# Normalised multi-head cross-attention followed by a gated cell feed-forward with residual

A Trainium2 kernel in raw Bass, and a series of changes to it. Each change is traced through the code, then its result is given.

The kernel runs explicit instruction streams on SP, Pool, PE, ACT and DVE, ordered only by counting semaphores. A prologue loads and splits the inputs into high and low bf16 parts, normalises `x` in two halves and transposes the context in seven groups. A V phase of 17 turns of three key tiles then builds `V` and chunks 1 to 16 of head 0's `K`, with row maxima from 16 products of 408 columns per query tile. The main phase runs eight heads by two query halves, with scores in `sc`, maxima in `mxb`, sums in `acc` and all K, query and output products passing one at a time through the PSUM tensor `bank`. `bank_ready`, `bank_hi` and `bank_free` carry each use of `bank` from the PE through ACT, the DVE or both, and `yT` gathers the attention output.

## The inputs

The reference program's inputs, by name, type and shape:

~~~text
x: float32 [1, 1024, 128]
ctx_768: float32 [1, 6404, 96]
L0_xattn_Wq: float32 [128, 512]
L0_xattn_Wk: float32 [96, 512]
L0_xattn_Wv: float32 [96, 512]
L0_xattn_Wo: float32 [512, 128]
L0_xattn_bo: float32 [128]
L0_ffn_wf: float32 [128, 128]
L0_ffn_uf: float32 [128, 128]
L0_ffn_bf: float32 [128]
L0_ffn_wi: float32 [128, 128]
L0_ffn_ui: float32 [128, 128]
L0_ffn_bi: float32 [128]
L0_ffn_wc: float32 [128, 128]
L0_ffn_uc: float32 [128, 128]
L0_ffn_bc: float32 [128]
L0_ffn_wo: float32 [128, 128]
L0_ffn_uo: float32 [128, 128]
L0_ffn_bo: float32 [128]
L0_ffn_in_c: float32 [128]
~~~

## The kernel

This version passes the check below. Parts that the changes do not touch are left out, as marked.

~~~python
from contextlib import ExitStack
import numpy as np
import concourse.bass as bass
from concourse import mybir
F32 = mybir.dt.float32
BF16 = mybir.dt.bfloat16
ALU = mybir.AluOpType
ACT = mybir.ActivationFunctionType
AX = mybir.AxisListType
ds = bass.ds
P = 128
HEADS = 8
DH = 64
DM = 128
DC = 96
NQ = 1024
NKV = 6404
SCALE = DH ** -0.5
EPS = 1e-5
TILES = (NKV + P - 1) // P
WHOLE = NKV // P
LAST = NKV - WHOLE * P
UNROLL = 3
TURNS = TILES // UNROLL
CHUNK = UNROLL * P
QG = 512
QT = QG // P
HALVES = NQ // QG
VW = 2 * DH + 1
AUG = DC + 2
POOL_COLS = 320
KEYS = TILES * P
LAG = UNROLL
MAX_TURNS = TURNS - 1
MAX_KEYS = KEYS // MAX_TURNS
MX = MAX_TURNS * QT
MX_SLOTS = [(0,), (1,), (2, 3)]
CT = 8
GROUPS = -(-TILES // CT)
CTX_LOADS = [(0, 2 * CT), (2 * CT, 4 * CT), (4 * CT, WHOLE)]
LN_STEPS = 8
TWO_ONES = float(np.array([0x3F803F80], np.uint32).view(np.float32)[0])
# ... lines 43 to 51 left out
PRO_USES = [("QP", 0)] + [("K", i) for i in range(TURNS)] + [("QL", 0), ("QP", 1), ("QL", 1)]
TAIL_USES = [("Y", 0), ("OT", 0), ("Y", 1)]
BASE_0 = len(PRO_USES)
BASE_1 = BASE_0 + len(head_uses(True, False))
PER_HEAD = len(head_uses(False, False))
BASE_LAST = BASE_1 + (HEADS - 2) * PER_HEAD
BASE_TAIL = BASE_LAST + len(head_uses(False, True))
def build(nc, x, ctx_768, Wq, Wk, Wv, Wo, xbo, wf, uf, bf, wi, ui, bi, wc, uc, bc, wo, uo, fbo, in_c, out):
    stack = ExitStack()
    with stack:
        def sb(name, shape, dt):
            return stack.enter_context(nc.sbuf_tensor(name, shape, dt))
        def sem(name):
            return stack.enter_context(nc.semaphore(name))
        V = sb("V", [P, TILES * HEADS * VW], BF16)
        V4 = V[:, :].rearrange("p (t h c) -> p t h c", t=TILES, h=HEADS)
        K = sb("K", [P, 2 * KEYS], BF16)
# ... lines 69 to 128 left out
        sc = [stack.enter_context(nc.psum_tensor(f"sc{i}", [P, 512], F32)) for i in range(UNROLL)]
        mxb = [stack.enter_context(nc.psum_tensor(f"mxb{i}", [P, 512], F32)) for i in range(2)]
        acc = stack.enter_context(nc.psum_tensor("acc", [P, 2, 512], F32))
        bank = stack.enter_context(nc.psum_tensor("bank", [P, 512], F32))
# ... lines 133 to 160 left out
        v_ready = sem("v_ready")
        v_hi = sem("v_hi")
        v_lo_dve = sem("v_lo_dve")
        v_kept = sem("v_kept")
        v_lo_pool = sem("v_lo_pool")
        gate_step = sem("gate_step")
        y_start = sem("y_start")
        bank_ready = sem("bank_ready")
        bank_hi = sem("bank_hi")
        bank_free = sem("bank_free")
        mx_ready = sem("mx_ready")
        rows_ready = sem("rows_ready")
        rows_kept = sem("rows_kept")
# ... lines 174 to 195 left out
        def use(h, first, last, half, what):
            at = (0 if half == 0 else len(bank_uses(first, last, 0))) + bank_uses(first, last, half).index(what)
            return base(h, first, last) + at
        def k_use(h, first, i, kind):
            if kind in ("open", "last"):
                return use(h, first, False, 0, ("K", i))
            return use(h, first, False, 0, ("K", 1)) + (i - 1)
        def over_heads(eng, body):
            body(0, 0, True, False)
            with eng.Fori(0, (HEADS - 2) // 2) as pair:
                body(pair * 2 + 1, 1, False, False)
                body(pair * 2 + 2, 0, False, False)
            body(HEADS - 1, 1, False, True)
        block = stack.enter_context(nc.Block())
        @block.sync
        def _(sp):
            keys = ctx_768[0, 0:WHOLE * P].rearrange("(p t) c -> p t c", p=P)
            for n, n0, n1 in ((0, 0, QT), (1, QT, 2 * QT)):
                sp.dma_start(x_raw[:, n0:n1, :],
                             x[0].rearrange("(n p) d -> p n d", p=P)[:, n0:n1, :]).then_inc(load_x[n], 16)
                if n == 0:
                    sp.dma_start(Wk_raw, Wk).then_inc(load_wk, 16)
                    sp.dma_start(Wq_raw, Wq).then_inc(load_wq, 16)
            for n, (a, b) in enumerate(CTX_LOADS):
                if n > 0:
                    sp.dma_start(ctx_raw[:, a:b, :], keys[:, a:b, :]).then_inc(load_ctx[n], 16)
            sp.dma_start(ctx_raw[0:LAST, WHOLE, :], ctx_768[0, WHOLE * P:NKV]).then_inc(load_ctx[2], 16)
            sp.dma_start(ctx_raw[LAST:P, WHOLE, :], ctx_768[0, 0:P - LAST]).then_inc(load_ctx[2], 16)
            sp.dma_start(Wv_raw, Wv).then_inc(load_wv, 16)
            for a in range(2):
                sp.dma_start(Wo_raw[a * DH:(a + 1) * DH, :].rearrange("p (h c) -> p h c", h=HEADS),
                             Wo.rearrange("(h p) c -> p h c", p=DH)).then_inc(load_wv, 16)
            for n, w in enumerate([wf, wi, wc, uf, ui, uc, wo, uo]):
                sp.dma_start(gate_raw[:, n, :], w).then_inc(load_g, 16)
            for n, w in enumerate([bf, bi, bc]):
                sp.dma_start(cols[:, n:n + 1], w.rearrange("(p a) -> p a", a=1)).then_inc(load_g, 16)
            sp.dma_start(cols[:, 5:6], in_c.rearrange("(p a) -> p a", a=1)).then_inc(load_g, 16)
            sp.dma_start(cbc, in_c.rearrange("(a d) -> a d", a=1).broadcast_to([P, P])).then_inc(load_g, 16)
            sp.dma_start(cols[:, 3:4], fbo.rearrange("(p a) -> p a", a=1)).then_inc(load_bias, 16)
            sp.dma_start(cols[:, 4:5], xbo.rearrange("(p a) -> p a", a=1)).then_inc(load_bias, 16)
            sp.wait_ge(bank_free, use(HEADS - 2, False, False, 1, ("Y", 1)) + 1)
            sp.dma_start(x_late, x[0].rearrange("(n p) d -> p n d", p=P)).then_inc(load_late, 16)
            for half in range(HALVES):
                sp.wait_ge(res_done, half + 1)
                sp.dma_start(out[0].rearrange("(n p) d -> p n d", p=P)[:, half * QT:(half + 1) * QT, :],
                             res[:, half * QT:(half + 1) * QT, :]).then_inc(stored, 16)
            sp.wait_ge(stored, 16 * HALVES)
        @block.gpsimd
        def _(pool):
            def inverse_root(n0, n1, step, v):
                pool.wait_ge(step, v + 6)
                pool.wait_ge(power_ready, 1)
                pool.tensor_tensor(stat[:, 1, n0:n1], stat[:, 2, n0:n1], stat[:, 3, n0:n1],
                                   ALU.pow).then_inc(step, 1)
            pool.memset(stat[:, 3, :], -0.5).then_inc(power_ready, 1)
            pool.memset(ident[:, :], 0.0).then_inc(ident_ready, 1)
            pool.wait_ge(ident_ready, 1)
            nc.gpsimd.affine_select(out=ident[:, :], in_=ident[:, :], compare_op=ALU.not_equal, fill=1.0,
                                    base=0, pattern=[[-1, P]], channel_multiplier=1).then_inc(ident_ready, 1)
            pool.wait_ge(ident_ready, 2)
            pool.tensor_copy(identb[:, :], ident[:, :]).then_inc(ident_ready, 1)
            def context_low(g):
                a, b = g * CT * DC, min((g + 1) * CT, TILES) * DC
                pool.wait_ge(nat_hi_done, g + 1)
                pool.tensor_tensor(nat_lo[:, a:b], raw[:, a:b], nat_hi[:, a:b], ALU.subtract).then_inc(nat_lo_done, 1)
            context_low(0)
            inverse_root(0, QT, ln_step, 0)
            for g in range(1, 4):
                context_low(g)
            inverse_root(QT, 2 * QT, ln_step, LN_STEPS)
            for g in range(4, GROUPS):
                context_low(g)
            pool.wait_ge(w_hi, 4)
            pool.tensor_tensor(Wv_lo[:, :], Wv_raw, Wv_hi[:, :], ALU.subtract).then_inc(pool_w, 1)
            pool.tensor_tensor(Wo_lo[:, :], Wo_raw, Wo_hi[:, :], ALU.subtract).then_inc(pool_w, 1)
            pool.memset(yT[:, :], 0.0).then_inc(y_start, 1)
            pool.wait_ge(load_bias, 32)
            pool.wait_ge(y_start, 1)
            pool.tensor_scalar(yT[:, :], yT[:, :], cols[:, 4:5], None, ALU.add).then_inc(y_start, 1)
            def v_low(t, n, b, rows):
                pool.wait_ge(v_kept, n + 1)
                v = V[0:rows, ds(t * HEADS * VW, HEADS * VW)].rearrange("p (h c) -> p h c", h=HEADS)
                pool.tensor_tensor(v[:, :, DH + 1:VW], prob[0:rows, b, :].rearrange("p (h c) -> p h c", h=HEADS),
                                   v[:, :, 0:DH], ALU.subtract).then_inc(v_lo_pool, 1)
            with pool.Fori(0, TURNS - 1) as i:
                v_low(i * UNROLL + 1, i * 2, 1, P)
                v_low(i * UNROLL + 2, i * 2 + 1, 2, P)
            pool.memset(V4[:, 0:WHOLE, :, DH], 1.0).then_inc(ones_ready, 1)
            v_low(TILES - 2, 2 * TURNS - 2, 1, P)
            pool.wait_ge(v_lo_pool, 2 * TURNS - 1)
            v_low(TILES - 1, 2 * TURNS - 1, 2, LAST)
            def low_part(n, j):
                pool.wait_ge(p_ready, n + 1)
                hi = prob[:, j, :].bitcast(BF16).rearrange("p (q two) -> p q two", two=2)[:, :, 1]
                pool.tensor_tensor(prob_lo[:, j, 0:POOL_COLS], prob[:, j, 0:POOL_COLS], hi[:, 0:POOL_COLS],
                                   ALU.subtract).then_inc(lo_pool, 1)
# ... lines 292 to 297 left out
        def _(pe):
# ... lines 299 to 308 left out
            def x_turned(n):
                pe.wait_ge(ln_step, (n + 1) * LN_STEPS)
                if n > 0:
                    pe.wait_ge(xT_lo, n)
                for k in range(QT):
                    m = pe.transpose(acc[:, 0, k * P:(k + 1) * P], x_raw[:, n * QT + k, :], ident[:, :])
                m.then_inc(xT_ready, 1)
            def context_turned(g):
                for nat, kept, taken, banks, ready in ((nat_hi, nat_hi_done, cT_hi, (mxb[0], sc[2]), cT_hi_ready),
                                                       (nat_lo, nat_lo_done, cT_lo, (mxb[1], acc[:, 1, :]),
                                                        cT_lo_ready)):
                    b = banks[g % 2][:, :] if g % 2 == 0 or banks[0] is mxb[0] else banks[1]
                    pe.wait_ge(kept, g + 1)
                    if g >= 2:
                        pe.wait_ge(taken, g - 1)
                    for j in range(min(CT, TILES - g * CT)):
                        off = (g * CT + j) * DC
                        m = pe.transpose(b.bitcast(BF16)[0:DC, j * P:(j + 1) * P], nat[:, off:off + DC],
                                         identb[:, :])
                    m.then_inc(ready, 1)
# ... lines 329 to 336 left out
            def q_low_part(head, n):
                take_bank(n)
                pe.matmul(bank[0:DC, :], WkT[:, ds(head * DC, DC)], q_low[:, :], start=True,
                          stop=True).then_inc(bank_ready, 1)
            def k_part(head, i, n):
                take_bank(n)
                whi = WkD_hi[:, :, :, :].rearrange("p h a d -> p (h a d)")[:, ds(head * P, P)]
                wlo = WkD_lo[:, :, :, :].rearrange("p h a d -> p (h a d)")[:, ds(head * P, P)]
                chi = ctx_hi[0:DC, ds(i * CHUNK, CHUNK)]
                clo = ctx_lo[0:DC, ds(i * CHUNK, CHUNK)]
                pe.matmul(bank[:, 0:CHUNK], whi, chi, start=True, stop=False)
                pe.matmul(bank[:, 0:CHUNK], wlo, chi, start=False, stop=False)
                pe.matmul(bank[:, 0:CHUNK], whi, clo, start=False, stop=True).then_inc(bank_ready, 1)
            def max_product(par, half, i, qt, m):
                if m is not None:
                    pe.wait_ge(mx_taken, m - 1)
                q = half * QG + qt * P
                pe.matmul(mxb[qt % 2][:, 0:MAX_KEYS], qA[:, par, q:q + P],
                          K[:, ds(par * KEYS + i * MAX_KEYS, MAX_KEYS)], start=True, stop=True).then_inc(mx_ready, 1)
            def minus_max_rows(g):
                pe.wait_ge(mx_taken, (g + 1) * MX)
                pe.wait_ge(max_step, g * 3 + 3)
                for qt in range(QT):
                    m = pe.transpose(mxb[1][:, :].bitcast(BF16)[0:2, qt * P:(qt + 1) * P], neg_max2[:, qt, :],
                                     identb[:, :])
                m.then_inc(rows_ready, 1)
# ... lines 363 to 365 left out
            pe.wait_ge(wsplit, 2)
            pe.wait_ge(xT_lo, 1)
            q_part(0, 0, 0)
            context_turned(2)
            k_part(0, 0, 1)
            context_turned(3)
            x_turned(1)
            for g in range(4, GROUPS):
                context_turned(g)
            pe.wait_ge(load_g, 13 * 16)
            pe.wait_ge(wT_kept, 2)
            for n in range(5):
                b = sc[0] if n < 4 else sc[1]
                m = pe.transpose(b[:, (n % 4) * P:(n % 4 + 1) * P], gate_raw[:, [0, 1, 2, 6, 7][n], :], ident[:, :])
                if n >= 3:
                    m.then_inc(wT_ready, 1)
            pe.wait_ge(cT_hi, GROUPS)
            pe.wait_ge(cT_lo, GROUPS)
            pe.wait_ge(pool_w, 2)
            pe.wait_ge(wT_kept, 4)
            pe.wait_ge(gate_step, 4)
            def v_tile(i, j, first):
                if not first:
                    if j == 0:
                        pe.wait_ge(v_lo_dve, i)
                    else:
                        pe.wait_ge(v_kept, i * 2 + (j - 2))
                chi = ctx_hi[0:DC, ds((i * UNROLL + j) * P, P)]
                clo = ctx_lo[0:DC, ds((i * UNROLL + j) * P, P)]
                pe.matmul(sc[j][:, :], chi, Wv_hi[:, :], start=True, stop=False)
                pe.matmul(sc[j][:, :], chi, Wv_lo[:, :], start=False, stop=False)
                pe.matmul(sc[j][:, :], clo, Wv_hi[:, :], start=False, stop=True).then_inc(v_ready, 1)
            def v_turn(i, first, last):
                for j in range(UNROLL):
                    v_tile(i, j, first)
                    maxima = ((0, 1), (2,), (3,))[j]
                    for qt in maxima:
                        if qt == 1 and not last:
                            k_part(0, i + 2, i + 3)
                        if qt == 0:
                            pe.wait_ge(bank_free, i + 3)
                        max_product(0, 0, i, qt, None if first and qt < 2 else i * QT + qt)
            k_part(0, 1, 2)
            v_turn(0, True, False)
            with pe.Fori(1, TURNS - 2) as i:
                v_turn(i, False, False)
            v_turn(TURNS - 2, False, True)
            v_tile(TURNS - 1, 0, False)
            q_low_part(0, TURNS + 1)
            v_tile(TURNS - 1, 1, False)
            minus_max_rows(0)
            q_part(0, 1, TURNS + 2)
            v_tile(TURNS - 1, 2, False)
            q_low_part(0, TURNS + 3)
            def group_turn(h, par, half, first, last, i, kind):
                g = h * HALVES + half
                n0 = g * TILES + i * UNROLL
                npar, nhalf = (par, 1) if half == 0 else (1 - par, 0)
                start = first and half == 0 and kind == "open"
                q = slice(half * QG, (half + 1) * QG)
                def u(what):
                    return use(h, first, last, half, what)
                def maxima(qt):
                    max_product(npar, nhalf, i, qt, (g + 1) * MX + i * QT + qt)
                with_maxima = kind != "last" and not (last and half == 1)
                for j in range(UNROLL):
                    n = n0 + j
                    if not start:
                        pe.wait_ge(p_ready, n - 2)
                    if start and j == 0:
                        pe.wait_ge(v_lo_dve, TURNS)
                        pe.wait_ge(v_lo_pool, 2 * TURNS)
                        pe.wait_ge(ones_ready, 4)
                    tile = ds(par * KEYS + (i * UNROLL + j) * P, P)
                    pe.matmul(sc[j][:, :], K[:, tile], qA[:, par, q], start=True, stop=False)
                    if kind == "open" and j == 0:
                        pe.wait_ge(rows_kept, g + 1)
                    pe.matmul(sc[j][:, :], ctx_hi[0:AUG, ds((i * UNROLL + j) * P, P)], qB[0:AUG, par, q],
                              start=False, stop=True).then_inc(sc_ready, 1)
                    if kind == "last" and j == 0 and not (first and half == 0):
                        turn_heads(g, u(("OT", half)))
                    if kind == "last" and j == 2 and not (last and half == 1):
                        minus_max_rows(g + 1)
                    if not start:
                        hv, tv = h, (i - 1) * UNROLL + j
                        if kind == "open":
                            hv, tv = (h if half == 1 else h - 1), TILES - LAG + j
                        p_times_v(hv, tv, n - LAG, j, kind == "second" and j == 0, g)
                    if with_maxima and j < 2:
                        for qt in MX_SLOTS[j]:
                            maxima(qt)
                    if kind == "open" and j == 0 and not first:
                        out_product(h - 1, u(("Y", half)))
                    if j == 1 and half == 0 and not last:
                        k_part(h + 1, i, k_use(h, first, i, kind))
                    if kind == "open" and j == 2 and not last:
                        q_part(h + 1, half, u(("QP", half)))
                    if kind == "second" and j == 0 and not last:
                        q_low_part(h + 1, u(("QL", half)))
                    if with_maxima and j == 2:
                        for qt in MX_SLOTS[j]:
                            maxima(qt)
# ... lines 468 to 516 left out
            for half in range(HALVES):
# ... lines 518 to 523 left out
                for w, b in enumerate([sc[2][:, :], acc[:, 0, :], acc[:, 1, :]]):
                    if half == 0 and w == 1:
                        pe.wait_ge(acc_taken, HEADS * HALVES)
                    if half == 1:
                        pe.wait_ge(gate_done, w + 1)
                    pe.matmul(b, gateT[:, w, :], xn2T[:, s], start=True, stop=True).then_inc(gate_ready, 1)
            for half in range(HALVES):
                s = slice(half * QG, (half + 1) * QG)
                pe.matmul(sc[half][:, :], gateT[:, 3, :], xn2T[:, s], start=True, stop=False)
                pe.wait_ge(cell_step, 3 * (half + 1))
                pe.matmul(sc[half][:, :], gateT[:, 4, :], cT[:, s], start=False, stop=True).then_inc(o_ready, 1)
            for half in range(HALVES):
                pe.wait_ge(h_done, half + 1)
                for k in range(QT):
                    c = (half * QT + k) * P
                    m = pe.transpose(mxb[half][:, k * P:(k + 1) * P], hT[:, c:c + P], ident[:, :])
                m.then_inc(h_rows, 1)
        @block.scalar
        def _(act):
            keys = ctx_768[0, 0:WHOLE * P].rearrange("(p t) c -> p t c", p=P)
            a, b = CTX_LOADS[0]
            act.dma_start(ctx_raw[:, a:b, :], keys[:, a:b, :]).then_inc(load_ctx[0], 16)
            def context_split(g):
                a, b = g * CT, min((g + 1) * CT, TILES)
                n = min(g // 2, 2)
                act.wait_ge(load_ctx[n], 48 if n == 2 else 16)
                act.copy(nat_hi[:, a * DC:b * DC], raw[:, a * DC:b * DC]).then_inc(nat_hi_done, 1)
            def context_high(g):
                a, b = g * CT * P, min((g + 1) * CT, TILES) * P
                act.wait_ge(cT_hi_ready, g + 1)
                act.copy(ctx_hi[0:DC, a:b], [mxb[0], sc[2]][g % 2][:, :].bitcast(BF16)[0:DC, 0:b - a]
                         ).then_inc(cT_hi, 1)
            def x_high(n):
                act.wait_ge(xT_ready, n + 1)
                act.copy(xnT_hi[:, n * QG:(n + 1) * QG], acc[:, 0, :]).then_inc(xT_hi, 1)
            context_split(0)
            context_split(1)
            act.wait_ge(load_wk, 16)
            act.wait_ge(load_wq, 16)
            for w, hi in ((Wk_raw, WkD_hi), (Wq_raw, WqD_hi)):
                m = w.shape[0]
                act.copy(hi[0:m, :, :, :], w.rearrange("p (h a d) -> p h a d", h=HEADS, a=1)
                         .broadcast_to([m, HEADS, 2, DH])).then_inc(w_hi, 1)
            for n in range(2):
                act.wait_ge(wT_ready, n + 1)
                act.copy(WkT[0:DH, n * 4 * DC:(n + 1) * 4 * DC], sc[n][0:DH, 0:4 * DC]).then_inc(wT_kept, 1)
            context_high(0)
            x_high(0)
            context_split(2)
            context_high(1)
            context_split(3)
            def q_high(par, half, n, nb):
                act.wait_ge(bank_ready, n + 1)
                act.copy(qA[:, par, half * QG:(half + 1) * QG], bank[:, :]).then_inc(bank_hi, 1)
            def q_low_out(par, half, n):
                act.wait_ge(bank_ready, n + 1)
                act.copy(qB[0:DC, par, half * QG:(half + 1) * QG], bank[0:DC, :]).then_inc(bank_free, 1)
            def k_high(par, i, n):
                act.wait_ge(bank_ready, n + 1)
                act.copy(K[:, ds(par * KEYS + i * CHUNK, CHUNK)], bank[:, 0:CHUNK]).then_inc(bank_hi, 1)
            q_high(0, 0, 0, None)
            context_high(2)
            k_high(0, 0, 1)
            context_split(4)
            context_high(3)
            x_high(1)
            for g in (5, 6):
                context_split(g)
            act.wait_ge(load_wv, 48)
            act.copy(Wv_hi[:, :], Wv_raw).then_inc(w_hi, 1)
            act.copy(Wo_hi[:, :], Wo_raw).then_inc(w_hi, 1)
            for g in range(4, GROUPS):
                context_high(g)
            act.wait_ge(wT_ready, 3)
            act.copy(gateT[:, 0:4, :].rearrange("p a b -> p (a b)"), sc[0][:, :]).then_inc(wT_kept, 1)
            act.wait_ge(wT_ready, 4)
            act.copy(gateT[:, 4, :], sc[1][:, 0:P]).then_inc(wT_kept, 1)
            def v_high(t, n, b, rows):
                act.wait_ge(v_ready, t + 1)
                off = t * HEADS * VW
                dst = V[0:rows, ds(off, HEADS * VW)].rearrange("p (h c) -> p h c", h=HEADS)[:, :, 0:DH]
                act.copy(dst, sc[b][0:rows, :].rearrange("p (h c) -> p h c", h=HEADS)).then_inc(v_hi, 1)
                if b > 0:
                    if n is not None:
                        act.wait_ge(v_lo_pool, n)
                    act.copy(prob[0:rows, b, :], sc[b][0:rows, :]).then_inc(v_kept, 1)
            def v_turn(i, first, last):
                for j in range(UNROLL):
                    v_high(i * UNROLL + j, None if first else i * 2 + j - 2, j, P)
                    if j == 0 and not last:
                        k_high(0, i + 2, i + 3)
            k_high(0, 1, 2)
            v_turn(0, True, False)
            with act.Fori(1, TURNS - 2) as i:
                v_turn(i, False, False)
            v_turn(TURNS - 2, False, True)
            act.wait_ge(ones_ready, 2)
            v_high(TILES - 3, None, 0, P)
            q_low_out(0, 0, TURNS + 1)
            v_high(TILES - 2, 2 * TURNS - 3, 1, P)
            def minus_max_rows(g, par, half):
                act.wait_ge(rows_ready, g + 1)
                act.copy(qB[DC:AUG, par, half * QG:(half + 1) * QG],
                         mxb[1][:, :].bitcast(BF16)[0:2, 0:QG]).then_inc(rows_kept, 1)
            def exp_tile(n, j, fresh):
                act.wait_ge(sc_ready, n + 1)
# ... lines 630 to 632 left out
            def group_turn(h, par, half, first, last, i, kind):
                g = h * HALVES + half
                n0 = g * TILES + i * UNROLL
                start = first and half == 0 and kind == "open"
                def u(what):
                    return use(h, first, last, half, what)
                for j in range(UNROLL):
                    if kind == "last" and j == 0 and not (first and half == 0):
                        heads_high(u(("OT", half)))
                    if kind == "last" and j == 2 and not (last and half == 1):
                        minus_max_rows(g + 1, par if half == 0 else 1 - par, 1 - half)
                    if kind == "open" and j == 2 and not start:
                        take_sums(g, n0)
                    exp_tile(n0 + j, j, start)
                    if j == 1 and half == 0 and not last:
                        k_high(1 - par, i, k_use(h, first, i, kind))
                    if kind == "open" and j == 2 and not last:
                        q_high(1 - par, half, u(("QP", half)), None)
                    if kind == "second" and j == 0 and not last:
                        q_low_out(1 - par, half, u(("QL", half)))
            def take_sums(g, n):
                act.wait_ge(pv_done, n)
                if not (isinstance(g, int) and g == 1):
                    act.wait_ge(fin_step, (g - 1) * 3)
                act.copy(acc_raw[:, :, :].rearrange("p (b t) c -> p b (t c)", b=2),
                         acc[:, :, 0:2 * VW]).then_inc(acc_taken, 1)
            def heads_high(n):
                act.wait_ge(bank_ready, n + 1)
                act.copy(oT4[0:DH, :, 0, :], bank[0:DH, 0:2 * P].rearrange("p (k q) -> p k q", k=2))
                act.copy(oT4[0:DH, :, 1, :], bank[DH:P, 0:2 * P].rearrange("p (k q) -> p k q", k=2)
                         ).then_inc(bank_hi, 1)
            def head_body(h, par, first, last):
                for half in range(HALVES):
                    group_turn(h, par, half, first, last, 0, "open")
                    group_turn(h, par, half, first, last, 1, "second")
                    with act.Fori(2, TURNS - 1) as i:
                        group_turn(h, par, half, first, last, i, "loop")
                    group_turn(h, par, half, first, last, TURNS - 1, "last")
            minus_max_rows(0, 0, 0)
            q_high(0, 1, TURNS + 2, None)
            v_high(TILES - 1, 2 * TURNS - 2, 2, LAST)
            q_low_out(0, 1, TURNS + 3)
            over_heads(act, head_body)
            take_sums(HEADS * HALVES, HEADS * HALVES * TILES)
            heads_high(BASE_TAIL + 1)
            act.wait_ge(pv_done, HEADS * HALVES * TILES)
            act.wait_ge(gate_step, 5)
            for half in range(HALVES):
                s = slice(half * QG, (half + 1) * QG)
                act.wait_ge(xn2_ready, half + 1)
                act.copy(xn2T[:, s], mxb[half][:, :]).then_inc(xn2_kept, 1)
                for w, (dst, fn) in enumerate([(fT, ACT.Sigmoid), (iT, ACT.Sigmoid), (gT, ACT.Tanh)]):
                    act.wait_ge(gate_ready, 3 * half + w + 1)
# ... lines 686 to 692 left out
        def _(dve):
            def layer_norm(src, dst, sq, n0, n1, sem_, v):
                n = n1 - n0
                mean, var = stat[:, 0, n0:n1], stat[:, 1, n0:n1]
                nrm = stat[:, 2, n0:n1]
                dve.tensor_reduce(mean, src[:, n0:n1, :], AX.X, ALU.add).then_inc(sem_, 1)
                dve.wait_ge(sem_, v + 1)
                dve.tensor_scalar(mean, mean, 1.0 / DM, None, ALU.mult).then_inc(sem_, 1)
                dve.wait_ge(sem_, v + 2)
                dve.tensor_tensor(dst[:, n0:n1, :], src[:, n0:n1, :],
                                  mean.rearrange("p (n a) -> p n a", a=1).broadcast_to([P, n, DM]),
                                  ALU.subtract).then_inc(sem_, 1)
                dve.wait_ge(sem_, v + 3)
                dve.tensor_tensor(sq[:, n0:n1, :], dst[:, n0:n1, :], dst[:, n0:n1, :], ALU.mult).then_inc(sem_, 1)
                dve.wait_ge(sem_, v + 4)
                dve.tensor_reduce(var, sq[:, n0:n1, :], AX.X, ALU.add).then_inc(sem_, 1)
                dve.wait_ge(sem_, v + 5)
                dve.tensor_scalar(nrm, var, 1.0 / DM, EPS, ALU.mult, ALU.add).then_inc(sem_, 1)
                dve.wait_ge(sem_, v + 6)
                dve.wait_ge(sem_, v + 7)
                dve.tensor_tensor(dst[:, n0:n1, :], dst[:, n0:n1, :],
                                  var.rearrange("p (n a) -> p n a", a=1).broadcast_to([P, n, DM]),
                                  ALU.mult).then_inc(sem_, 1)
            dve.memset(q_low[DH:P, :], 0.0).then_inc(zeros_ready, 1)
            dve.memset(WkT[DH:P, :], 0.0).then_inc(zeros_ready, 1)
            dve.memset(V4[:, WHOLE, :, :], 0.0).then_inc(ones_ready, 1)
            dve.wait_ge(ones_ready, 1)
            dve.memset(V4[0:LAST, WHOLE, :, DH], 1.0).then_inc(ones_ready, 1)
            def q_low_dve(par, half, n, nh):
                dve.wait_ge(bank_hi, nh)
                dve.tensor_tensor(q_low[0:DH, :], bank[0:DH, :], qA[0:DH, par, half * QG:(half + 1) * QG],
                                  ALU.subtract).then_inc(bank_free, 1)
            def k_low(par, i, nh):
                dve.wait_ge(bank_hi, nh)
                k = K[DH:P, ds(par * KEYS + i * CHUNK, CHUNK)]
                dve.tensor_tensor(k, bank[DH:P, 0:CHUNK], k, ALU.subtract).then_inc(bank_free, 1)
            def x_low(n):
                dve.wait_ge(xT_hi, n + 1)
                s = slice(n * QG, (n + 1) * QG)
                dve.tensor_tensor(xnT_lo[:, s], acc[:, 0, :], xnT_hi[:, s], ALU.subtract).then_inc(xT_lo, 1)
            def context_low(g):
                a, b = g * CT * P, min((g + 1) * CT, TILES) * P
                bank_g = mxb[1][:, :] if g % 2 == 0 else acc[:, 1, :]
                dve.wait_ge(cT_lo_ready, g + 1)
                dve.tensor_copy(ctx_lo[0:DC, a:b], bank_g.bitcast(BF16)[0:DC, 0:b - a]).then_inc(cT_lo, 1)
            dve.wait_ge(load_x[0], 16)
            layer_norm(x_raw, x_raw, x_sq, 0, QT, ln_step, 0)
            for n, (w, hi, lo) in enumerate([(Wk_raw, WkD_hi, WkD_lo), (Wq_raw, WqD_hi, WqD_lo)]):
                m = w.shape[0]
                dve.wait_ge(w_hi, n + 1)
                dve.tensor_tensor(lo[0:m, :, :, :], w.rearrange("p (h a d) -> p h a d", h=HEADS, a=1)
                                  .broadcast_to([m, HEADS, 2, DH]), hi[0:m, :, :, :],
                                  ALU.subtract).then_inc(wsplit, 1)
            context_low(0)
            x_low(0)
            dve.wait_ge(load_x[1], 16)
            layer_norm(x_raw, x_raw, x_sq, QT, 2 * QT, ln_step, LN_STEPS)
            context_low(1)
            q_low_dve(0, 0, 0, 1)
            context_low(2)
            k_low(0, 0, 2)
            context_low(3)
            x_low(1)
            dve.memset(ctx_hi[DC:AUG, :].bitcast(F32), TWO_ONES).then_inc(ones_ready, 1)
            for g in range(4, GROUPS):
                context_low(g)
            dve.wait_ge(load_g, 13 * 16)
            for w in range(3):
                dve.tensor_tensor(gsum[:, w, :], gate_raw[:, 3 + w, :], cbc, ALU.mult).then_inc(gate_step, 1)
            dve.wait_ge(gate_step, 3)
            dve.tensor_reduce(gate_bias[:, :], gsum, AX.X, ALU.add).then_inc(gate_step, 1)
            dve.wait_ge(gate_step, 4)
            dve.tensor_tensor(gate_bias[:, :], gate_bias[:, :], cols[:, 0:3], ALU.add).then_inc(gate_step, 1)
            def hand(uses, what, half=None):
                n = 0
                for k in uses:
                    if k[0] in ("QP", "K", "OT"):
                        n += 1
                    if k == what:
                        return n
                return n
# ... lines 774 to 777 left out
            hbt = hbl + hand(head_uses(False, True), None)
            def hands(h, first, last, half, what):
                b = hb0 if first else hbl if last else (h - 1) * per + hb1
                if half == 1:
                    b = b + hand(bank_uses(first, last, 0), None)
                return b + hand(bank_uses(first, last, half), what)
            def reduce_max(i, qt, m, fresh):
                if fresh is not None:
                    dve.wait_ge(max_step, fresh)
                dve.wait_ge(mx_ready, m + 1)
                dve.tensor_reduce(part_max[:, qt, ds(i, 1)], mxb[qt % 2][:, 0:MAX_KEYS], AX.X,
                                  ALU.max).then_inc(mx_taken, 1)
            def minus_max(g1):
                dve.wait_ge(mx_taken, g1 * MX)
                if not (isinstance(g1, int) and g1 == 1):
                    dve.wait_ge(max_step, (g1 - 1) * 3)
                dve.tensor_reduce(neg_max[:, :], part_max[:, :, :], AX.X, ALU.max, negate=True).then_inc(max_step, 1)
                dve.wait_ge(max_step, (g1 - 1) * 3 + 1)
                dve.tensor_copy(neg_max2[:, :, 0], neg_max[:, :]).then_inc(max_step, 1)
                dve.wait_ge(max_step, (g1 - 1) * 3 + 2)
                dve.tensor_tensor(neg_max2[:, :, 1], neg_max[:, :], neg_max2[:, :, 0],
                                  ALU.subtract).then_inc(max_step, 1)
            def v_low(t, b, rows):
                dve.wait_ge(v_hi, t + 1)
                v = V[0:rows, ds(t * HEADS * VW, HEADS * VW)].rearrange("p (h c) -> p h c", h=HEADS)
                dve.tensor_tensor(v[:, :, DH + 1:VW], sc[b][0:rows, :].rearrange("p (h c) -> p h c", h=HEADS),
                                  v[:, :, 0:DH], ALU.subtract).then_inc(v_lo_dve, 1)
            def v_turn(i, last):
                reduce_max(i, 0, i * QT, None)
                v_low(i * UNROLL, 0, P)
                reduce_max(i, 1, i * QT + 1, None)
                if not last:
                    k_low(0, i + 2, i + 4)
                reduce_max(i, 2, i * QT + 2, None)
                reduce_max(i, 3, i * QT + 3, None)
            k_low(0, 1, 3)
            with dve.Fori(0, TURNS - 2) as i:
                v_turn(i, False)
            v_turn(TURNS - 2, True)
            v_low(TILES - UNROLL, 0, P)
            minus_max(1)
            q_low_dve(0, 1, 0, TURNS + 2)
            def low_part(n, j):
                dve.wait_ge(p_ready, n + 1)
                hi = prob[:, j, :].bitcast(BF16).rearrange("p (q two) -> p q two", two=2)[:, :, 1]
                dve.tensor_tensor(prob_lo[:, j, POOL_COLS:QG], prob[:, j, POOL_COLS:QG], hi[:, POOL_COLS:QG],
                                  ALU.subtract).then_inc(lo_dve, 1)
            def add_output(half, n):
                dve.wait_ge(bank_ready, n + 1)
                y = yT[:, half * QG:(half + 1) * QG]
                dve.tensor_tensor(y, bank[:, :], y, ALU.add).then_inc(bank_free, 1)
            def divide(g1):
                dve.wait_ge(acc_taken, g1)
                dve.reciprocal(rden[:, :], acc_raw[:, :, DH]).then_inc(fin_step, 1)
                dve.tensor_tensor(o_norm[:, :, :], acc_raw[:, :, 0:DH], acc_raw[:, :, DH + 1:VW],
                                  ALU.add).then_inc(fin_step, 1)
                dve.wait_ge(fin_step, (g1 - 1) * 3 + 2)
                dve.tensor_tensor(o_norm[:, :, :], o_norm[:, :, :],
                                  rden[:, :].rearrange("p (n a) -> p n a", a=1).broadcast_to([P, QT, DH]),
                                  ALU.mult).then_inc(fin_step, 1)
            def heads_low(nh):
                dve.wait_ge(bank_hi, nh)
                for a in range(2):
                    m = dve.tensor_tensor(oT4[DH:P, :, a, :],
                                          bank[a * DH:(a + 1) * DH, 0:2 * P].rearrange("p (k q) -> p k q", k=2),
                                          oT4[0:DH, :, a, :], ALU.subtract)
                m.then_inc(bank_free, 1)
            def group_turn(h, par, half, first, last, i, kind):
                g = h * HALVES + half
                n0 = g * TILES + i * UNROLL
                start = first and half == 0 and kind == "open"
                with_maxima = kind != "last" and not (last and half == 1)
                def maxima(qt):
                    if with_maxima:
                        reduce_max(i, qt, (g + 1) * MX + i * QT + qt, g * 3 + 1 if kind == "open" else None)
                if not start:
                    low_part(n0 - 1, UNROLL - 1)
                if kind == "second" and not last:
                    q_low_dve(1 - par, half, 0, hands(h, first, last, half, ("QP", half)))
                if kind == "last" and not (last and half == 1):
                    minus_max(g + 2)
                if kind == "last" and not (first and half == 0):
                    heads_low(hands(h, first, last, half, ("OT", half)))
                maxima(0)
                if kind == "open" and not first:
                    add_output(half, use(h, first, last, half, ("Y", half)))
                low_part(n0, 0)
                maxima(1)
                if kind == "second" and not (first and half == 0):
                    divide(g)
                low_part(n0 + 1, 1)
                if half == 0 and not last:
                    if kind in ("open", "last"):
                        k_low(1 - par, i, hands(h, first, last, half, ("K", i)))
                    else:
                        k_low(1 - par, i, hands(h, first, last, half, ("K", 1)) + (i - 1))
                maxima(2)
                maxima(3)
            def head_body(h, par, first, last):
                for half in range(HALVES):
                    group_turn(h, par, half, first, last, 0, "open")
                    group_turn(h, par, half, first, last, 1, "second")
                    with dve.Fori(2, TURNS - 1) as i:
                        group_turn(h, par, half, first, last, i, "loop")
                    group_turn(h, par, half, first, last, TURNS - 1, "last")
            dve.wait_ge(y_start, 2)
            over_heads(dve, head_body)
            n_last = HEADS * HALVES * TILES
            low_part(n_last - 1, (TILES - 1) % UNROLL)
            add_output(0, BASE_TAIL)
            divide(HEADS * HALVES)
            heads_low(hbt + 1)
# ... lines 890 to 892 left out
            for half in range(HALVES):
                a, b = half * QT, (half + 1) * QT
                dve.wait_ge(y_rows, half + 1)
                dve.tensor_tensor(x1[:, a:b, :], sc[half][:, :].rearrange("p (n d) -> p n d", d=DM),
                                  x_late[:, a:b, :], ALU.add).then_inc(x1_step, 1)
                dve.wait_ge(x1_step, (1 + LN_STEPS) * half + 1)
                layer_norm(x1, xc, sq2, a, b, x1_step, (1 + LN_STEPS) * half + 1)
# ... lines 900 to 911 left out
_INS = ["x", "ctx_768", "L0_xattn_Wq", "L0_xattn_Wk", "L0_xattn_Wv", "L0_xattn_Wo", "L0_xattn_bo",
        "L0_ffn_wf", "L0_ffn_uf", "L0_ffn_bf", "L0_ffn_wi", "L0_ffn_ui", "L0_ffn_bi",
        "L0_ffn_wc", "L0_ffn_uc", "L0_ffn_bc", "L0_ffn_wo", "L0_ffn_uo", "L0_ffn_bo", "L0_ffn_in_c"]
def kernel(**inputs):
# ... lines 916 to 921 left out
    for name in _INS:
        a = _np.ascontiguousarray(inputs[name])
        arrays[f"in_{name}_dram"] = a
        args.append(nc.dram_tensor(f"in_{name}_dram", a.shape, _mybir.dt.from_np(a.dtype), kind="ExternalInput").ap())
    out = nc.dram_tensor("out_0_dram", (1, NQ, DM), _mybir.dt.float32, kind="ExternalOutput").ap()
# ... lines 927 to 930 left out
~~~

## The check

Each version is built for the chip and then run in the instruction-level simulator with its race detector on. The run must end, and the outputs must be finite and agree with the reference within bounds. A version can fail by a data race (a PSUM bank conflict among them), a semaphore race, a deadlock, NaN or inf, wrong values, a read of memory that it has not written, or a refusal by the build. The simulator fills memory that was never written with NaN and refuses most reads of bytes that still belong to an earlier tile.

## Change 1, to the kernel above

~~~diff
--- before.py
+++ after.py
@@ -802,18 +802,11 @@
                 v = V[0:rows, ds(t * HEADS * VW, HEADS * VW)].rearrange("p (h c) -> p h c", h=HEADS)
                 dve.tensor_tensor(v[:, :, DH + 1:VW], sc[b][0:rows, :].rearrange("p (h c) -> p h c", h=HEADS),
                                   v[:, :, 0:DH], ALU.subtract).then_inc(v_lo_dve, 1)
-            def v_turn(i, last):
-                reduce_max(i, 0, i * QT, None)
+            with dve.Fori(0, TURNS - 1) as i:
+                k_low(0, i + 1, i + 3)
                 v_low(i * UNROLL, 0, P)
-                reduce_max(i, 1, i * QT + 1, None)
-                if not last:
-                    k_low(0, i + 2, i + 4)
-                reduce_max(i, 2, i * QT + 2, None)
-                reduce_max(i, 3, i * QT + 3, None)
-            k_low(0, 1, 3)
-            with dve.Fori(0, TURNS - 2) as i:
-                v_turn(i, False)
-            v_turn(TURNS - 2, True)
+                for qt in range(QT):
+                    reduce_max(i, qt, i * QT + qt, None)
             v_low(TILES - UNROLL, 0, P)
             minus_max(1)
             q_low_dve(0, 1, 0, TURNS + 2)
@@ -880,7 +873,6 @@
                     with dve.Fori(2, TURNS - 1) as i:
                         group_turn(h, par, half, first, last, i, "loop")
                     group_turn(h, par, half, first, last, TURNS - 1, "last")
-            dve.wait_ge(y_start, 2)
             over_heads(dve, head_body)
             n_last = HEADS * HALVES * TILES
             low_part(n_last - 1, (TILES - 1) % UNROLL)
~~~

The DVE's V-phase loop now runs `k_low` for chunk `i + 1`, then `v_low`, then the four `reduce_max` calls, and the DVE's wait on `y_start` before `over_heads` is removed. Two things are to be checked: whether Pool's initialisation of `yT` is still ordered before `add_output`, and whether the new order supplies every `bank_free`, `v_lo_dve` and `mx_taken` count the PE waits for.

Pool's memset of `yT` and its `tensor_scalar` stand in its queue before every `v_low`. The Trainium skill (GPSIMD Engine Reference) states that a core starts its next instruction after its share of the last, and that an instruction completes when all eight cores are done. So 34 counts of `v_lo_pool` imply both writes. The PE runs `pe.wait_ge(v_lo_pool, 2 * TURNS)` before head 0's first score product. `add_output` first runs in head 1, on a `bank_ready` count beyond the 21 uses of `PRO_USES`, which the PE gives after that wait. This chain orders `yT` without `y_start`.

Chunk 0 leaves `bank_free` at 2, so `k_low` for chunk `i + 1` gives `i + 3`, the PE's wait in turn `i`. Its `bank_hi` comes from a `k_high` that ACT issues one turn earlier, or before the loop. `v_low` needs ACT's `v_high` of tile 3i, and from the PE's turn `i` only `v_tile(i, 0)`, which waits for `v_lo_dve` at `i`. Products 2 and 3 wait for `mx_taken` at 4i + 1 and 4i + 2, from the first two `reduce_max` calls. Sixteen trips reach chunk 16, and no wait points forward.

Verdict: it passes the check.

Result: the version passed the check.

## Change 2, on top of change 1

~~~diff
--- before.py
+++ after.py
@@ -164,7 +164,6 @@
         v_kept = sem("v_kept")
         v_lo_pool = sem("v_lo_pool")
         gate_step = sem("gate_step")
-        y_start = sem("y_start")
         bank_ready = sem("bank_ready")
         bank_hi = sem("bank_hi")
         bank_free = sem("bank_free")
@@ -213,26 +212,15 @@
             for n, n0, n1 in ((0, 0, QT), (1, QT, 2 * QT)):
                 sp.dma_start(x_raw[:, n0:n1, :],
                              x[0].rearrange("(n p) d -> p n d", p=P)[:, n0:n1, :]).then_inc(load_x[n], 16)
-                if n == 0:
-                    sp.dma_start(Wk_raw, Wk).then_inc(load_wk, 16)
-                    sp.dma_start(Wq_raw, Wq).then_inc(load_wq, 16)
-            for n, (a, b) in enumerate(CTX_LOADS):
-                if n > 0:
-                    sp.dma_start(ctx_raw[:, a:b, :], keys[:, a:b, :]).then_inc(load_ctx[n], 16)
+            sp.dma_start(Wk_raw, Wk).then_inc(load_wk, 16)
+            a, b = CTX_LOADS[1]
+            sp.dma_start(ctx_raw[:, a:b, :], keys[:, a:b, :]).then_inc(load_ctx[1], 16)
             sp.dma_start(ctx_raw[0:LAST, WHOLE, :], ctx_768[0, WHOLE * P:NKV]).then_inc(load_ctx[2], 16)
             sp.dma_start(ctx_raw[LAST:P, WHOLE, :], ctx_768[0, 0:P - LAST]).then_inc(load_ctx[2], 16)
             sp.dma_start(Wv_raw, Wv).then_inc(load_wv, 16)
             for a in range(2):
                 sp.dma_start(Wo_raw[a * DH:(a + 1) * DH, :].rearrange("p (h c) -> p h c", h=HEADS),
                              Wo.rearrange("(h p) c -> p h c", p=DH)).then_inc(load_wv, 16)
-            for n, w in enumerate([wf, wi, wc, uf, ui, uc, wo, uo]):
-                sp.dma_start(gate_raw[:, n, :], w).then_inc(load_g, 16)
-            for n, w in enumerate([bf, bi, bc]):
-                sp.dma_start(cols[:, n:n + 1], w.rearrange("(p a) -> p a", a=1)).then_inc(load_g, 16)
-            sp.dma_start(cols[:, 5:6], in_c.rearrange("(p a) -> p a", a=1)).then_inc(load_g, 16)
-            sp.dma_start(cbc, in_c.rearrange("(a d) -> a d", a=1).broadcast_to([P, P])).then_inc(load_g, 16)
-            sp.dma_start(cols[:, 3:4], fbo.rearrange("(p a) -> p a", a=1)).then_inc(load_bias, 16)
-            sp.dma_start(cols[:, 4:5], xbo.rearrange("(p a) -> p a", a=1)).then_inc(load_bias, 16)
             sp.wait_ge(bank_free, use(HEADS - 2, False, False, 1, ("Y", 1)) + 1)
             sp.dma_start(x_late, x[0].rearrange("(n p) d -> p n d", p=P)).then_inc(load_late, 16)
             for half in range(HALVES):
@@ -268,10 +256,6 @@
             pool.wait_ge(w_hi, 4)
             pool.tensor_tensor(Wv_lo[:, :], Wv_raw, Wv_hi[:, :], ALU.subtract).then_inc(pool_w, 1)
             pool.tensor_tensor(Wo_lo[:, :], Wo_raw, Wo_hi[:, :], ALU.subtract).then_inc(pool_w, 1)
-            pool.memset(yT[:, :], 0.0).then_inc(y_start, 1)
-            pool.wait_ge(load_bias, 32)
-            pool.wait_ge(y_start, 1)
-            pool.tensor_scalar(yT[:, :], yT[:, :], cols[:, 4:5], None, ALU.add).then_inc(y_start, 1)
             def v_low(t, n, b, rows):
                 pool.wait_ge(v_kept, n + 1)
                 v = V[0:rows, ds(t * HEADS * VW, HEADS * VW)].rearrange("p (h c) -> p h c", h=HEADS)
@@ -541,8 +525,19 @@
         @block.scalar
         def _(act):
             keys = ctx_768[0, 0:WHOLE * P].rearrange("(p t) c -> p t c", p=P)
-            a, b = CTX_LOADS[0]
-            act.dma_start(ctx_raw[:, a:b, :], keys[:, a:b, :]).then_inc(load_ctx[0], 16)
+            for n, (a, b) in enumerate(CTX_LOADS):
+                if n != 1:
+                    act.dma_start(ctx_raw[:, a:b, :], keys[:, a:b, :]).then_inc(load_ctx[n], 16)
+                if n == 0:
+                    act.dma_start(Wq_raw, Wq).then_inc(load_wq, 16)
+            for n, w in enumerate([wf, wi, wc, uf, ui, uc, wo, uo]):
+                act.dma_start(gate_raw[:, n, :], w).then_inc(load_g, 16)
+            for n, w in enumerate([bf, bi, bc]):
+                act.dma_start(cols[:, n:n + 1], w.rearrange("(p a) -> p a", a=1)).then_inc(load_g, 16)
+            act.dma_start(cols[:, 5:6], in_c.rearrange("(p a) -> p a", a=1)).then_inc(load_g, 16)
+            act.dma_start(cbc, in_c.rearrange("(a d) -> a d", a=1).broadcast_to([P, P])).then_inc(load_g, 16)
+            act.dma_start(cols[:, 3:4], fbo.rearrange("(p a) -> p a", a=1)).then_inc(load_bias, 16)
+            act.dma_start(cols[:, 4:5], xbo.rearrange("(p a) -> p a", a=1)).then_inc(load_bias, 16)
             def context_split(g):
                 a, b = g * CT, min((g + 1) * CT, TILES)
                 n = min(g // 2, 2)
@@ -607,16 +602,13 @@
                     if n is not None:
                         act.wait_ge(v_lo_pool, n)
                     act.copy(prob[0:rows, b, :], sc[b][0:rows, :]).then_inc(v_kept, 1)
-            def v_turn(i, first, last):
+            def v_turn(i, first):
+                k_high(0, i + 1, i + 2)
                 for j in range(UNROLL):
                     v_high(i * UNROLL + j, None if first else i * 2 + j - 2, j, P)
-                    if j == 0 and not last:
-                        k_high(0, i + 2, i + 3)
-            k_high(0, 1, 2)
-            v_turn(0, True, False)
-            with act.Fori(1, TURNS - 2) as i:
-                v_turn(i, False, False)
-            v_turn(TURNS - 2, False, True)
+            v_turn(0, True)
+            with act.Fori(1, TURNS - 1) as i:
+                v_turn(i, False)
             act.wait_ge(ones_ready, 2)
             v_high(TILES - 3, None, 0, P)
             q_low_out(0, 0, TURNS + 1)
@@ -763,6 +755,10 @@
             dve.tensor_reduce(gate_bias[:, :], gsum, AX.X, ALU.add).then_inc(gate_step, 1)
             dve.wait_ge(gate_step, 4)
             dve.tensor_tensor(gate_bias[:, :], gate_bias[:, :], cols[:, 0:3], ALU.add).then_inc(gate_step, 1)
+            dve.wait_ge(load_bias, 32)
+            dve.memset(yT[:, :], 0.0).then_inc(gate_step, 1)
+            dve.wait_ge(gate_step, 6)
+            dve.tensor_scalar(yT[:, :], yT[:, :], cols[:, 4:5], None, ALU.add).then_inc(gate_step, 1)
             def hand(uses, what, half=None):
                 n = 0
                 for k in uses:
~~~

Several loads move to the scalar queue, the initialisation of `yT` moves from Pool to the DVE under `gate_step`, and ACT calls `k_high` at the head of each V turn. Two things are to be checked: whether the initialisation of `yT` is ordered before `add_output` reads it, and whether `k_high`'s place in ACT's order lets the PE and DVE loops advance.

On the DVE `gate_step` reaches 5 with `gate_bias`, 6 with the memset of `yT` and 7 with the addition. `dve.wait_ge(gate_step, 6)` separates the two writes, and `load_bias` reaches 32 from ACT's two loads. The Trainium skill (VectorE: DVE Perf Modes) asks for a semaphore on a same-engine read after write. For `add_output` the chain is the later `v_low` counts, the PE's `pe.wait_ge(v_lo_dve, TURNS)`, then `bank_ready`. No printed Pool line touches `yT` any more, and ACT's wait for 5 still means `gate_bias`. The moved loads keep their totals: 13 loads on `load_g`, and counts of 16 + 32 on `load_ctx[2]`.

The PE issues `k_part` for chunk `i + 1` in turn `i - 1`, or before turn 0. ACT reaches `k_high` for it after the three `v_high` calls of turn `i - 1`, whose tiles the PE issues without needing that chunk. `k_high` gives `bank_hi` at `i + 3`, the DVE's `k_low` heads its turn `i` and gives `bank_free` at `i + 3`, and the PE's first product of turn `i` proceeds. ACT's sixteen turns copy chunks 1 to 16.

Verdict: it passes the check.

Result: the version passed the check.

## Change 3, to the kernel above

~~~diff
--- before.py
+++ after.py
@@ -763,6 +763,10 @@
             dve.tensor_reduce(gate_bias[:, :], gsum, AX.X, ALU.add).then_inc(gate_step, 1)
             dve.wait_ge(gate_step, 4)
             dve.tensor_tensor(gate_bias[:, :], gate_bias[:, :], cols[:, 0:3], ALU.add).then_inc(gate_step, 1)
+            dve.wait_ge(load_bias, 32)
+            dve.memset(yT[:, :], 0.0).then_inc(gate_step, 1)
+            dve.wait_ge(gate_step, 6)
+            dve.tensor_scalar(yT[:, :], yT[:, :], cols[:, 4:5], None, ALU.add).then_inc(gate_step, 1)
             def hand(uses, what, half=None):
                 n = 0
                 for k in uses:
~~~

The DVE gains a wait on `load_bias`, a memset of `yT` and an addition of `cols[:, 4:5]` to it, both counted on `gate_step`, while Pool's code stays. Two things are to be checked: whether every pair of accesses to `yT` by Pool and the DVE is ordered by a semaphore, and whether the waits on `gate_step` still cover `gate_bias` with the two added increments.

Pool's queue holds `pool.memset(yT[:, :], 0.0)` and the addition of `cols[:, 4:5]`; the DVE's queue now holds the same two writes. The DVE's last contact with Pool before them is `context_low(6)`, which waits for `cT_lo_ready` at 7, behind the PE's wait for `nat_lo_done` at 7. Pool gives that count before its two weight subtractions and its memset. Between it and the end of the added lines the DVE waits only for `load_g`, `load_bias` and its own `gate_step`. Pool in turn waits for `w_hi` from ACT, `load_bias` and its own `y_start`. The DVE waits for `y_start` only ahead of `over_heads`, so its memset has no order against Pool's memset.

`gate_step` still reaches 5 with `gate_bias`, and the added counts are 6 and 7. The PE's wait for 4 and ACT's for 5 keep their meaning.

The memset is the DVE's first write to `yT`, so the race is met there; its `tensor_scalar`, next in the queue, is equally unordered against Pool's. With both memsets first and both additions after them, `yT` can hold the bias twice.

Verdict: it fails with a data race.

Result: the version failed with a data race.

~~~text
RaceCondition: Single-core race (core 0)
WRITE(yT) without proper synchronization with prior op WRITE(yT) which is Pool instruction #21, but this WRITE is only synchronized with Pool instructions through #18.
Prior Instruction I-118 :  PL Memset out=[dt.float32@yT_set:[[1024, 128], [1, 1024]]] mode=Const constant=0  update:S[y_start]++1
Current Instruction I-4456 : DVE Memset wait:S[load_bias]>=32 out=[dt.float32@yT_set:[[1024, 128], [1, 1024]]] mode=Const constant=0  update:S[gate_step]++1
~~~
